# A change to a kernel

A Trainium2 kernel in raw Bass. Each change is traced through the code before it is run; then its result is given, and at the end why.

## The inputs

From the reference program:

~~~python
kernel_name = 'mk_gnn_preln_d4_gnn_r8_c3aec7'
~~~

The reference program's inputs, by name, type and shape:

~~~text
x: float32 [1250, 512]
src: int32 [20000]
dst: int32 [20000]
edge_type_2: int32 [20000]
node_vec1: float32 [1250, 1]
L0_gnn_f_w1: float32 [64, 16]
L0_gnn_f_b1: float32 [16]
L0_gnn_f_w2: float32 [16, 16]
L0_gnn_f_b2: float32 [16]
L0_gnn_s1_w: float32 [4, 16, 512]
L0_gnn_s1_b: float32 [4, 512]
L0_gnn_b1_w: float32 [4, 16, 512]
L0_gnn_b1_b: float32 [4, 512]
L0_gnn_wq: float32 [4, 512, 512]
L0_gnn_bq: float32 [4, 512]
L0_gnn_wk: float32 [4, 512, 512]
L0_gnn_bk: float32 [4, 512]
L0_gnn_wv: float32 [4, 512, 512]
L0_gnn_bv: float32 [4, 512]
L0_gnn_wo: float32 [4, 512, 512]
L0_gnn_bo: float32 [4, 512]
L0_gnn_s2_w: float32 [4, 16, 512]
L0_gnn_s2_b: float32 [4, 512]
L0_gnn_b2_w: float32 [4, 16, 512]
L0_gnn_b2_b: float32 [4, 512]
L0_gnn_m_w1: float32 [4, 512, 512]
L0_gnn_m_b1: float32 [4, 512]
L0_gnn_m_w2: float32 [4, 512, 512]
L0_gnn_m_b2: float32 [4, 512]
L1_gnn_wc: float32 [512, 512]
L1_gnn_wn: float32 [512, 512]
L1_gnn_bias: float32 [512]
L2_gnn_basis1: float32 [30, 512, 512]
L2_gnn_att1: float32 [2, 30]
L2_gnn_gate_w1: float32 [2, 512, 1]
L2_gnn_root1: float32 [512, 512]
L2_gnn_bias1: float32 [512]
L2_gnn_basis2: float32 [30, 512, 512]
L2_gnn_att2: float32 [2, 30]
L2_gnn_gate_w2: float32 [2, 512, 1]
L2_gnn_root2: float32 [512, 512]
L2_gnn_bias2: float32 [512]
L3_gnn_label: int32 [1]
L3_gnn_W1_l: float32 [512, 512]
L3_gnn_W1_r: float32 [512, 512]
L3_gnn_b1: float32 [512]
L3_gnn_W2_l: float32 [512, 512]
L3_gnn_W2_r: float32 [512, 512]
L3_gnn_b2: float32 [512]
~~~

## The kernel

This version passes the check below. Parts that the changes do not touch are left out, as marked.

~~~python
from contextlib import ExitStack
import numpy as np
import concourse.bass as bass
from concourse import mybir
F32, F32R, F16, BF16 = mybir.dt.float32, mybir.dt.float32r, mybir.dt.float16, mybir.dt.bfloat16
I32 = mybir.dt.int32
ALU, ACT, AX = mybir.AluOpType, mybir.ActivationFunctionType, mybir.AxisListType
N, D, E = 1250, 512, 20000
P = 125
T = N // P
KD = D // 128
HEADS, BLOCKS, BASES = 4, 4, 30
DH = D // HEADS
COND, FREQS = 16, 32
EC = E // P
BUCKETS = 2 * T
RUNS = 4
PLACE = T * N + 12
GROUP, STEPS = 512, 4
GROUPS = (E + BUCKETS * (GROUP - 1)) // GROUP
SLOTS = GROUPS * STEPS
QUARTER = 314
HALF = 2 * QUARTER
HALVES = (0, N - HALF)
COLS = ((0, 418), (418, 416), (834, 416))
WIDE = ((0, 512), (512, 512), (1024, 226))
EPS = 1e-5
BIG = 1.0e30
PREP = (10, 20, 30)
COND_AT = (40, 43, 46)
PARTS = {None: range(6), 0: range(0, 1), 1: range(1, 4), 2: range(4, 6), 3: range(2, 6)}
TILES_BEFORE = (4, 7)
POST_BANKS = (4, 5, 2, 6, 7)
EARLY, LATE = 18, 12
class Job:
    def __init__(self, slot, full, reuse, emptied):
        self.slot, self.full, self.reuse, self.emptied = slot, full, reuse, emptied
class Walk:
    def __init__(self):
        self.n = 0
    def take(self):
        n, self.n = self.n, self.n + 1
        return Job(n % 2, n + 1, n // 2 or None, n // 2 + 1)
def at(i, per, k):
    return i * per + k
def plan_block(w):
    g = {"proj": {}, "mrow": {}, "den": {}, "out": {}}
    def project(h, part=None):
        if h < HEADS:
            g["proj"].setdefault(h, []).extend(w.take() for _ in PARTS[part])
    def max_row(h):
        if h < HEADS:
            g["mrow"][h] = [w.take() for _ in range(3)]
# ... lines 54 to 73 left out
LIN_PER_BLOCK = _w.n
class PostWalk:
    def __init__(self):
        self.n = 0
    def take(self):
        n, self.n = self.n, self.n + 1
        k = len(POST_BANKS)
        return Job(n % k, n + 1, n // k or None, n // k + 1)
def plan_post():
    w, g = PostWalk(), {}
    def tiles(*names):
        for name in names:
            g[name] = [w.take() for _ in range(T)]
    def woven(*names):
        for name in names:
            g[name] = []
        for _ in range(T):
            for name in names:
                g[name].append(w.take())
# ... lines 93 to 99 left out
    woven(("mean3", 1), ("self3", 1))
    return g
NORM1, NORM2, TURN2, NORM3, TURN3 = range(5)
POST_NORM = {NORM1: 2 * BLOCKS, NORM2: 2 * BLOCKS + 1, NORM3: 2 * BLOCKS + 2}
MIX = ([(n, (0, 1)) for n in range(80)] + [(n, (0,)) for n in range(80, BASES * KD)]
       + [(n, (1,)) for n in range(80, BASES * KD)])
class Score:
    def __init__(self, n, kind, h, j, before):
        self.n, self.slot, self.kind, self.h, self.j, self.before = n, n % 2, kind, h, j, before
def plan_scores():
    out, last = [], [None, None]
    def add(kind, h, j):
        s = Score(len(out), kind, h, j, last[len(out) % 2])
        last[s.slot] = s
        out.append(s)
    for j in range(2 * T):
        add("max", 0, j)
    for h in range(HEADS):
        for j in range(2 * T):
            add("exp", h, j)
            if h + 1 < HEADS:
                add("max", h + 1, j)
    return out
SCORES = {(s.kind, s.h, s.j): s for s in plan_scores()}
SCORES_PER_BLOCK = len(SCORES)
EXPS = MAXES = HEADS * 2 * T
def build(nc, a, out):
    stack = ExitStack()
    with stack:
        def sem(name):
            return stack.enter_context(nc.semaphore(name))
        def sb_in(ctx):
            return lambda name, shape, dt: ctx.enter_context(nc.sbuf_tensor(name, shape, dt))
        sb = sb_in(stack)
        mixed_d = nc.dram_tensor("mixed_d", (2, D, D), F32, kind="Internal").ap()
        gate_rows_d = nc.dram_tensor("gate_rows_d", (2, 2, D), F32, kind="Internal").ap()
        ct2_d = nc.dram_tensor("ct2_d", (N, N), F16, kind="Internal").ap()
        crow_d = nc.dram_tensor("crow_d", (N, N), F16, kind="Internal").ap()
        x = sb("x", [P, T, D], F32)
        yT = sb("yT", [128, KD, N], F32)
        big = sb("big", [128, T * D], F32)
        vrow = big[0:P, :].rearrange("p (t d) -> p t d", d=D)
        hidT = big[:, 0:KD * N].rearrange("p (k n) -> p k n", n=N)
        w = [sb(f"w{s}", [128, KD, D], F32) for s in range(3)]
        ident = sb("ident", [128, 128], F32)
# ... lines 145 to 158 left out
        ps = stack.enter_context(nc.psum_tensor("ps", [128, 8 * 512], F32))
        def in_banks(p, c0):
            return ps[0:p, c0:c0 + 1024].rearrange("p (b n) -> p b n", n=512)[:, :, 0:QUARTER]
        def in_quarters(rows):
            return rows.rearrange("p (b n) -> p b n", n=QUARTER)
        def lin_ps(job, parts, n, c0=0):
            return ps[0:parts, 3072 + 512 * job.slot + c0:3072 + 512 * job.slot + c0 + n]
        def post_ps(job, parts, n, c0=0):
            b = 512 * POST_BANKS[job.slot] + c0
            return ps[0:parts, b:b + n]
        def score_ps(slot):
            return in_banks(P, slot * 1024)
        o_ps = ps[:, 2048:3072]
        o_halves = in_banks(128, 2048)
        def scale_ps(t):
            return ps[0:P, (t % 2) * 1024:(t % 2) * 1024 + D]
        def turn_ps(t):
            return ps[:, (t % 2) * 1024 + 512:(t % 2) * 1024 + 1024].rearrange("p (k n) -> p k n", k=KD)
# ... lines 177 to 196 left out
        crow_copied = sem("crow_copied")
# ... lines 198 to 223 left out
        score_full = sem("score_full")
        exp_done = sem("exp_done")
        shifted = sem("shifted")
# ... lines 227 to 229 left out
        pv_done = sem("pv_done")
        psum_done = sem("psum_done")
# ... lines 232 to 239 left out
        def turned_counts(s):
            return prob[:].rearrange("p s n -> p (s n)").bitcast(F16)[:, (s % 3) * N:(s % 3 + 1) * N]
# ... lines 242 to 244 left out
        def per_node_rows(dt, half):
            return typed[:, half * (PLACE // 2):(half + 1) * (PLACE // 2)].bitcast(dt)[:, 0:T * N].rearrange("p (t n) -> p t n", n=N)
# ... lines 247 to 308 left out
        sm("qk_hi_end", [P, 5000 - (T - 1) * D], F32)
        lite_ring = sm("lite_ring", [128, 4, D], F32)
        sm("qk_lo_end", [P, 2504 - 4 * D], F32)
        lite_acc = sm("lite_acc", [128, 2, D], F32)[:]
        mlp.close()
        att = ExitStack()
        sl = sb_in(att)
        qk_hi = sl("qk_hi", [128, 2, 2, N], F32R)
        qk_lo = sl("qk_lo", [128, 2, 2, N], F32R)
        prob = sl("prob", [P, 3, HALF], F32)
        pacc = sl("pacc", [P, N], F32)
        oT = sl("oT", [128, N], F32)
        xn = pacc[:, 0:2 * D].rearrange("p (s d) -> p s d", d=D)
        y = prob[:].rearrange("p s n -> p (s n)")[:, 0:2 * D].rearrange("p (s d) -> p s d", d=D)
        skip_x_last = prob[:].rearrange("p s n -> p (s n)")[:, 2 * D:3 * D]
        junk = pacc[:].bitcast(F16)[:, 0:N]
        cw = sl("cw", [128, 4, D], F32R)
        stage = oT[:, 0:2 * D].rearrange("p (a d) -> p a d", d=D)
        shift = sl("shift", [P, N], F32)
        bias_r = sl("bias_r", [P, D], F32R)
        two_rows = sl("two_rows", [P, P], F32R)
        bcol = sl("bcol", [128, 3, KD], F32)
        mxp = sl("mxp", [P, T, 2], F32)
        nmx = sl("nmx", [P, T], F32R)
        mx = sl("mx", [P, T], F32)
        ident_r = sl("ident_r", [P, P + 1], F32R)
        rden = sl("rden", [P, T], F32)
        att.close()
        keep.close()
        post = ExitStack()
        so = sb_in(post)
        so("ct_place", [P, PLACE], F16)
        py = so("py", [P, 2, D], F32)
        pieces = so("pieces", [P, 2, T, D], F32R)
        counts_r = so("counts_r", [P, 2, T, P], F32R)
        ct2 = so("ct2", [P, T, N], F16)
        agg_all = so("agg", [128, T * D], F32)
# ... lines 346 to 390 left out
        def _(sp):
# ... lines 392 to 399 left out
            for layer in range(2):
                for r in range(2):
                    sp.dma_start(gate_rows_d[layer, r, :].rearrange("(k p) -> k p", p=128),
                                 a["gate_w"].rearrange("p (a k r) -> a r k p", a=2, r=2)[layer, r, :, :],
                                 allow_slow_non_contiguous=True).then_inc(gate_rows_out, 16)
            sp.wait_ge(payload_ready, 1)
            sp.dma_start(noise, a["node_vec1"].partition_broadcast(2 * FREQS)).then_inc(phase_ready, 16)
# ... lines 407 to 410 left out
            def load_block(i):
                sp.dma_start(brow[:], a["brow"][i].partition_broadcast(P)).then_inc(blkc_in, 16)
                sp.dma_start(bcol[:].rearrange("p k c -> p (k c)"), a["bcol"][i]).then_inc(blkc_in, 16)
            def load_second_matrices(i):
                sp.wait_ge(cw_ready, at(i, 2, 1))
                sp.dma_start(stage, a["cw2"][i]).then_inc(stage_in, 16)
# ... lines 417 to 425 left out
            for i in range(BLOCKS):
                g = plan_block(walk)
                def load(s, name, j):
                    sp.dma_start(w[s][:], a[name][j].rearrange("(k p) n -> p k n", p=128)).then_inc(w_in[s], 16)
# ... lines 430 to 434 left out
                def basis_chunks(b0, b1):
                    for b in range(b0, b1):
                        u = i * BASES + b
                        if u >= 4:
                            sp.wait_ge(lite_used, u - 3)
                        sp.dma_start(lite_ring[:, u % 4, :], a["basis1"][b, i * 128:(i + 1) * 128, :]).then_inc(lite_in[u % 4], 16)
                sp.wait_ge(score_full, at(i, SCORES_PER_BLOCK, SCORES_PER_BLOCK))
                if i == BLOCKS - 1:
                    sp.wait_ge(pv_done, at(i, EXPS, EXPS))
                    sp.wait_ge(psum_done, at(i, EXPS, EXPS))
                    sp.dma_start(skip_x, a["x"][0:(T - 1) * P, :].rearrange("(t p) d -> p t d", p=P)).then_inc(skip_in, 16)
                    sp.dma_start(skip_x_last, a["x"][(T - 1) * P:T * P, :]).then_inc(skip_in, 16)
# ... lines 447 to 501 left out
        def _(pool):
            def drained_inc(s):
                nc.gpsimd.drain().then_inc(s, 1)
# ... lines 505 to 539 left out
            def stack_matrices(ln, loads):
                pool.wait_ge(stage_in, loads)
                mine = cw[:, 2 * ln:2 * ln + 2, :]
                nc.gpsimd.tensor_tensor(mine, stage, zcol[:].unsqueeze(1).to_broadcast([128, 2, D]), ALU.add)
                nc.gpsimd.drain()
                for rows in (slice(32, 64), slice(96, 128)):
                    nc.gpsimd.tensor_tensor(mine[rows], stage[rows], mine[rows].bitcast(F32), ALU.subtract)
                    nc.gpsimd.drain()
# ... lines 548 to 562 left out
            def tile_powers(k):
                for t in range(T):
                    pool.wait_ge(tile_var, k * T + t + 1)
                    nc.gpsimd.tensor_tensor(rstd[:, t:t + 1], var[:, t:t + 1], mhalf[:, t:t + 1], ALU.pow).then_inc(tile_rstd, 1)
            for i in range(BLOCKS):
                for half in range(2):
# ... lines 569 to 583 left out
                    for h in range(HEADS):
                        for j in range(2 * T):
# ... lines 586 to 588 left out
                            p0 = c0 - HALVES[j // T]
                            pool.wait_ge(prob_ready, at(i, EXPS, n + 1))
                            if j == 0 and h:
                                pool.wait_ge(sums_read, at(i, HEADS, h))
                            if j % T == 0:
                                nc.gpsimd.tensor_tensor(pacc[:, c0:c0 + nn], prob[:, n % 3, p0:p0 + nn],
                                                        zcol[0:P, :].to_broadcast([P, nn]), ALU.add).then_inc(psum_done, 1)
                            else:
                                pool.wait_ge(psum_done, at(i, EXPS, n))
                                nc.gpsimd.tensor_tensor(pacc[:, c0:c0 + nn], pacc[:, c0:c0 + nn], prob[:, n % 3, p0:p0 + nn],
                                                        ALU.add).then_inc(psum_done, 1)
            g = plan_post()
            def late_load(dst_, src_, job, signal):
                pool.wait_ge(post_full, job.full)
                nc.gpsimd.dma_start(dst_, src_).then_inc(signal, 16)
            def matrix(name):
                return a[name].rearrange("(k p) n -> p k n", p=128)
            def count_rows(d):
                return d.rearrange("(t p) n -> p t n", p=P)
# ... lines 608 to 622 left out
        def _(dve):
            V = nc.vector
            def statistics(count):
                V.drain()
                for t in range(T):
                    V.bn_stats(stats[:, t % 2, :], x[:, t, :])
                    V.drain()
                    V.bn_aggr(mv[:, t, :], stats[:, t % 2, :])
                V.drain()
                V.tensor_scalar(var[:], mv[:, :, 1], EPS, None, ALU.add).then_inc(var_ready, 1)
                dve.wait_ge(rstd_ready, count)
                V.scalar_tensor_tensor(out=nmr[:], in0=mv[:, :, 0], scalar=-1.0, in1=rstd[:],
                                       op0=ALU.mult, op1=ALU.mult).then_inc(norm_ready, 1)
# ... lines 636 to 716 left out
            def first_norm():
                dve.wait_ge(pre_in, 80)
                statistics(1)
                dve.wait_ge(phase_ready, 16)
                V.tensor_scalar(turns, noise, freq[:], 1.0 / 16.0, ALU.mult, ALU.mult)
                V.drain()
                V.tensor_scalar(turns, turns, quarter[:], None, ALU.add)
                V.drain()
                V.tensor_scalar(whole, turns, 12582912.0, -12582912.0, ALU.add, ALU.add)
                V.drain()
                V.tensor_tensor(turns, turns, whole, ALU.subtract)
                V.drain().then_inc(emb_ready, 1)
            def finish_silu():
                dve.wait_ge(zexp_ready, 1)
                V.tensor_scalar(zexp, zexp, 1.0, None, ALU.add)
                V.drain()
                V.reciprocal(zexp, zexp)
                V.drain()
                V.tensor_tensor(silu, z, zexp, ALU.mult)
                V.drain().then_inc(silu_ready, 1)
            for _ in range(3):
                walk.take()
            cj = [walk.take() for _ in range(3)]
            def cond_low(n):
                (c0, nn), job = COLS[n], cj[n]
                dve.wait_ge(cond_hi, n + 1)
                V.scalar_tensor_tensor(out=condS[64:128, c0:c0 + nn],
                                       in0=ps[64:128, 3072 + 512 * job.slot:3072 + 512 * job.slot + nn],
                                       scalar=fb2[64:128, :], in1=condS[64:128, c0:c0 + nn].bitcast(F32),
                                       op0=ALU.add, op1=ALU.subtract).then_inc(lin_empty[job.slot], 1)
            dve.wait_ge(edge_placed, EC)
            V.tensor_copy(es[:].rearrange("p a s -> p (a s)"), o_ps[:, 0:2 * SLOTS])
            V.memset(condS[:, N:N + 2].bitcast(F32), 0.0)
            V.memset(two_rows[:].bitcast(F32), 0.0)
            V.memset(ident_r[:].bitcast(F32), 0.0)
            V.drain()
            V.tensor_copy(ident_r[:, 0:P], ident[0:P, 0:P])
            V.memset(two_rows[0:1, :].bitcast(F32), 1.0)
            V.memset(two_rows[32:33, :].bitcast(F32), 1.0)
            V.drain().then_inc(blk_done, 1)
            for g in range(GROUPS):
                if g >= 2:
                    dve.wait_ge(onehot_used, STEPS * (g - 1))
                V.tensor_tensor(onehot_dst[:, g % 2, :, :], col_iota[:, 0:P].unsqueeze(1).to_broadcast([128, STEPS, P]),
                                es[:, 1, g * STEPS:(g + 1) * STEPS].unsqueeze(2).to_broadcast([128, STEPS, P]), ALU.is_equal)
                for j in range(STEPS):
                    n = g * STEPS + j
                    if n >= 4:
                        dve.wait_ge(onehot_used, n - 3)
                    V.tensor_scalar(onehot_src[:, n % 4, :], col_iota[:], es[:, 0, n:n + 1], None, ALU.is_equal).then_inc(onehot_ready, 1)
                if g == PREP[0]:
                    first_norm()
                if g == PREP[2]:
                    finish_silu()
                if g - 2 in COND_AT:
                    cond_low(COND_AT.index(g - 2))
            dve.wait_ge(x0_ready, T)
            def add_counts(t):
                if t == 0:
                    dve.wait_ge(bucket_placed, GROUPS)
                V.tensor_tensor(ct[:, t, :], ct[:, t, :], typed1[:, t, :], ALU.add).then_inc(ct_ready, 1)
            def mask_row(s):
                dve.wait_ge(crow_copied, s + 1)
                if s % 2 == 0:
                    dve.wait_ge(ct2_out[s // 2], 16)
                V.tensor_scalar(mneg[:, s, :], turned_counts(s), 0.0, -BIG, ALU.is_equal, ALU.mult).then_inc(mneg_ready, 1)
            def tile_statistics(t):
                V.drain()
                V.bn_stats(stats[:, t % 2, :], x[:, t, :])
                V.drain()
                V.bn_aggr(mv[:, t, :], stats[:, t % 2, :])
                V.drain()
                V.tensor_scalar(var[:, t:t + 1], mv[:, t, 1:2], EPS, None, ALU.add).then_inc(tile_var, 1)
            def tile_shift(k, t):
                dve.wait_ge(tile_rstd, k * T + t + 1)
                V.scalar_tensor_tensor(out=nmr[:, t:t + 1], in0=mv[:, t, 0:1], scalar=-1.0, in1=rstd[:, t:t + 1],
                                       op0=ALU.mult, op1=ALU.mult).then_inc(tile_norm, 1)
            def tile_scale(k, t):
                n = k * T + t
                dve.wait_ge(scale_full, n + 1)
                dve.wait_ge(xn_ready, n + 1)
                if t >= 2:
                    dve.wait_ge(turn_full, n - 1)
                V.scalar_tensor_tensor(out=y[:, t % 2, :], in0=scale_ps(t), scalar=1.0, in1=xn[:, t % 2, :],
                                       op0=ALU.add, op1=ALU.mult).then_inc(scaled_ready, 1)
            def norm_tiles(k, update, beside=None):
                for t in range(T + 2):
                    if t < T:
                        update(t)
                        tile_statistics(t)
                    if 1 <= t <= T:
                        tile_shift(k, t - 1)
                    if t >= 2:
                        tile_scale(k, t - 2)
                    if t < T and beside is not None:
                        beside(t)
            norm_tiles(0, lambda t: None)
            for i in range(BLOCKS):
                g = plan_block(walk)
                def low_parts(h, part=None, beside=None):
                    for n in PARTS[part]:
                        job = g["proj"][h][n]
                        which, (c0, nn) = n // 3, COLS[n % 3]
                        if beside is not None and n:
                            beside(n - 1)
                        dve.wait_ge(hi_ready, at(i, 6 * HEADS, 6 * h + n + 1))
                        V.scalar_tensor_tensor(out=qk_lo[:, h % 2, which, c0:c0 + nn], in0=lin_ps(job, 128, nn),
                                               scalar=bcol[:, which, h:h + 1],
                                               in1=qk_hi[:, h % 2, which, c0:c0 + nn].bitcast(F32),
                                               op0=ALU.add, op1=ALU.subtract).then_inc(lin_empty[job.slot], 1)
                def masked_max(h, j):
                    s = SCORES["max", h, j]
                    t, c0 = j // 2, HALVES[j % 2]
                    dve.wait_ge(score_full, at(i, SCORES_PER_BLOCK, s.n + 1))
                    V.tensor_tensor_reduce(out=score_ps(s.slot), in0=score_ps(s.slot), in1=in_quarters(mneg[:, t, c0:c0 + HALF]),
                                           scale=1.0, scalar=-BIG, op0=ALU.add, op1=ALU.max,
                                           accum_out=mxp[:, t, j % 2:j % 2 + 1]).then_inc(max_done, 1)
                def negate_max(h):
                    V.drain()
                    V.tensor_tensor(mx[:], mxp[:, :, 0], mxp[:, :, 1], ALU.max)
                    V.drain()
                    V.tensor_scalar(nmx[:], mx[:], -1.0, None, ALU.mult)
                    V.drain().then_inc(neg_max_ready, 1)
                def two_counts(n):
                    add_counts(2 * n)
                    add_counts(2 * n + 1)
# ... lines 843 to 861 left out
                    dve.wait_ge(edges_counted, 2)
                    V.tensor_tensor(per_out, per_out, edges_out[:, :, 1], ALU.add)
                    V.tensor_scalar(per_in[:], per_in[:], 1.0, None, ALU.max)
                    V.drain()
                    V.reciprocal(per_out, per_out)
                    V.reciprocal(per_in[:], per_in[:])
                def add_out(h, t):
                    job = g["out"][h][t]
                    dve.wait_ge(lin_full, job.full)
                    V.scalar_tensor_tensor(out=x[:, t, :], in0=lin_ps(job, P, D), scalar=rden[:, t:t + 1],
                                           in1=x[:, t, :], op0=ALU.mult, op1=ALU.add).then_inc(lin_empty[job.slot], 1)
                def shift_scores(h, j):
                    s, n = SCORES["exp", h, j], h * 2 * T + j
                    c0 = HALVES[j // T]
                    dve.wait_ge(score_full, at(i, SCORES_PER_BLOCK, s.n + 1))
                    if n >= 3:
                        dve.wait_ge(pv_done, at(i, EXPS, n - 2))
                        dve.wait_ge(psum_done, at(i, EXPS, n - 2))
                    V.tensor_tensor(in_quarters(prob[:, n % 3, :]), score_ps(s.slot), in_quarters(shift[:, c0:c0 + HALF]),
                                    ALU.add).then_inc(shifted, 1)
                if i == 0:
                    for b in range(3):
                        dve.wait_ge(crow_out[b], 16 * len(range(b, T, 3)))
                for h in range(HEADS):
                    if h == 1:
                        dve.wait_ge(xbias_done, i + 1)
                    for job in g["mrow"][h][-2:]:
                        dve.wait_ge(lin_empty[job.slot], job.emptied)
                    for j in range(2 * T):
                        n = h * 2 * T + j
                        t, c0, nn = j % T, HALVES[j // T], HALF
                        shift_scores(h, j)
                        if h + 1 < HEADS:
                            masked_max(h + 1, j)
                        dve.wait_ge(exp_done, at(i, EXPS, n + 1))
                        V.scalar_tensor_tensor(out=prob[:, n % 3, 0:nn], in0=prob[:, n % 3, 0:nn], scalar=BIG,
                                               in1=ct[:, t, c0:c0 + nn], op0=ALU.min, op1=ALU.mult).then_inc(prob_ready, 1)
                        if h and 1 <= j <= T:
                            add_out(h - 1, j - 1)
                    if h + 1 < HEADS:
                        negate_max(h + 1)
                    if h + 2 < HEADS:
                        low_parts(h + 2, 0)
                        low_parts(h + 2, 1)
                    job = g["den"][h]
                    dve.wait_ge(lin_full, job.full)
                    V.tensor_scalar(rden[:], lin_ps(job, P, T), 1.0e-30, None, ALU.max).then_inc(lin_empty[job.slot], 1)
                    V.drain()
                    V.reciprocal(rden[:], rden[:])
                    V.drain().then_inc(sums_read, 1)
                    if h + 2 < HEADS:
                        low_parts(h + 2, 2)
                def mix_lite(b0, b1):
                    for b in range(b0, b1):
                        u = i * BASES + b
                        dve.wait_ge(lite_in[u % 4], 16 * (u // 4 + 1))
                        for r in range(2):
                            scale = att_w[:, r, b:b + 1]
                            if b == 0:
                                V.tensor_scalar(lite_acc[:, r, :], lite_ring[:, u % 4, :], scale, None, ALU.mult)
                            else:
                                V.scalar_tensor_tensor(out=lite_acc[:, r, :], in0=lite_ring[:, u % 4, :], scalar=scale,
                                                       in1=lite_acc[:, r, :], op0=ALU.mult, op1=ALU.add)
# ... lines 925 to 939 left out
                def add_down(t):
                    job = g["down"][t]
                    dve.wait_ge(lin_full, job.full)
                    V.tensor_tensor(x[:, t, :], x[:, t, :], lin_ps(job, P, D), ALU.add).then_inc(lin_empty[job.slot], 1)
                def mix_at(t):
                    late = BASES - EARLY
                    mix_lite(EARLY + late * t // T, EARLY + late * (t + 1) // T)
# ... lines 947 to 978 left out
            def add_row(row, t, read):
                dve.wait_ge(row_ready, read + t + 1)
                return V.tensor_tensor(x[:, t, :], x[:, t, :], brow[:, row, :], ALU.add)
            def split_rows(jobs, scale, extra, beside=None):
                for t, job in enumerate(jobs):
                    split[0] += 1
# ... lines 985 to 995 left out
                    mix(extra)
            def add_to(rows, t, job, scale=None):
                dve.wait_ge(post_full, job.full)
                if scale is None:
                    return V.tensor_tensor(rows[:, t, :], rows[:, t, :], post_ps(job, P, D), ALU.add)
                return V.scalar_tensor_tensor(out=rows[:, t, :], in0=post_ps(job, P, D), scalar=scale, in1=rows[:, t, :],
                                              op0=ALU.mult, op1=ALU.add)
            def gate_logits(layer, t):
                dve.wait_ge(row_ready, T * (NORM2, TURN2)[layer] + t + 1)
                if t == 0:
                    dve.wait_ge(gate_rows_in[layer], 16)
                for r in range(2):
                    V.tensor_tensor_reduce(out=ps[0:P, 0:D], in0=py[:, t % 2, :], in1=gate_row[layer][:, r, :],
                                           scale=1.0, scalar=0.0, op0=ALU.mult, op1=ALU.add,
                                           accum_out=gate[:, t, r:r + 1])
                    last = V.drain()
                last.then_inc(gate_read, 1)
            def gates(layer):
                dve.wait_ge(gate_exp, layer + 1)
                V.tensor_scalar(gate[:], gate[:], 1.0, None, ALU.add)
                V.drain()
                V.reciprocal(gate[:], gate[:])
                V.drain().then_inc(gate_ready, 1)
# ... lines 1019 to 1035 left out
            def one_relation(t):
                if t == 0:
                    dve.wait_ge(counts_ready, T)
                    dve.wait_ge(ct2_in, 16)
                for k in range(2 * t, min(2 * t + 2, T)):
                    V.tensor_tensor(ct[:, k, :], ct[:, k, :], ct2[:, k, :], ALU.subtract).then_inc(ct0_ready, 1)
# ... lines 1042 to 1056 left out
            for r in range(2):
                split_rows(g["msg", 1, r], lambda t: gate[:, t, r:r + 1], 0 if r else 2,
                           None if r else lambda t: add_row(2, t, T).then_inc(pbias_done, 1))
                V.drain()
                for t, job in enumerate(g["agg", 1, r]):
# ... lines 1062 to 1088 left out
        def _(act):
            A = nc.scalar
# ... lines 1091 to 1096 left out
            for g in range(GROUPS):
                act.wait_ge(*((group_full, g) if g else (onehot_used, STEPS)))
                if g >= RUNS:
                    act.wait_ge(bucket_placed, g - RUNS + 1)
                A.activation(run[:, g % RUNS, :], ps[0:P, (g % 2) * 1536:(g % 2) * 1536 + N], ACT.Copy).then_inc(run_ready, 1)
                if g + 1 < GROUPS:
                    A.activation(carry[:, (g + 1) % 2, :], ident16[:], ACT.Copy, scale=same[0:P, g:g + 1]).then_inc(carry_ready, 1)
                if g == PREP[0]:
                    act.wait_ge(norm_ready, 1)
                    for t in range(T):
                        A.activation(x[:, t, :], x[:, t, :], ACT.Relu, bias=nmr[:, t:t + 1], scale=rstd[:, t:t + 1]).then_inc(x0_ready, 1)
                    act.wait_ge(emb_ready, 1)
                    A.activation(emb, turns, ACT.Sin, scale=6.2831850)
                    A.drain().then_inc(emb_ready, 1)
                if g == PREP[1]:
# ... lines 1112 to 1114 left out
                    A.drain()
                    A.activation(zexp, z, ACT.Exp, scale=-1.0).then_inc(zexp_ready, 1)
                if g in COND_AT:
                    (c0, nn), job = COLS[COND_AT.index(g)], cj[COND_AT.index(g)]
                    act.wait_ge(lin_full, job.full)
                    A.activation(condS[:, c0:c0 + nn], lin_ps(job, 128, nn), ACT.Identity, bias=fb2[:]).then_inc(cond_hi, 1)
            def copy_turned(s):
                act.wait_ge(crow_ps_full, s + 1)
                if s >= 3:
                    act.wait_ge(crow_out[s % 3], 16 * (s // 3))
                    act.wait_ge(mneg_ready, s - 2)
                src_ps = o_ps[0:P, :].bitcast(F16)
                for t0, nt in ((0, 8), (8, T - 8)):
                    last = A.activation(turned_counts(s)[:, t0 * P:(t0 + nt) * P].rearrange("p (t n) -> p t n", n=P),
                                        src_ps[:, t0 * 128:t0 * 128 + nt * (P + 1)].rearrange("p (t n) -> p t n", n=P + 1)[:, :, 0:P],
                                        ACT.Copy, accum_out=edges_out[:, s, t0 // 8:t0 // 8 + 1])
                last.then_inc(crow_copied, 1)
            def norm(k):
                for t in range(T + 1):
                    if t < T:
                        act.wait_ge(tile_norm, k * T + t + 1)
                        if t >= 2:
                            act.wait_ge(scaled_ready, k * T + t - 1)
                        A.activation(xn[:, t % 2, :], x[:, t, :], ACT.Identity, bias=nmr[:, t:t + 1],
                                     scale=rstd[:, t:t + 1]).then_inc(xn_ready, 1)
                    if t:
                        act.wait_ge(turn_full, k * T + t)
                        A.activation(yT[:, :, (t - 1) * P:t * P], turn_ps(t - 1)[:, :, 0:P], ACT.Copy).then_inc(turned_ready, 1)
            norm(0)
            for i in range(BLOCKS):
                g = plan_block(walk)
                act.wait_ge(blkc_in, at(i, 32, 32))
                def high_parts(h, part=None):
                    for n in PARTS[part]:
                        job = g["proj"][h][n]
                        which, (c0, nn) = n // 3, COLS[n % 3]
                        act.wait_ge(lin_full, job.full)
                        A.activation(qk_hi[:, h % 2, which, c0:c0 + nn], lin_ps(job, 128, nn), ACT.Identity,
                                     bias=bcol[:, which, h:h + 1]).then_inc(hi_ready, 1)
                def max_row(h):
                    for n, job in enumerate(g["mrow"][h]):
                        t0, t1 = 4 * n, min(4 * n + 4, T)
                        act.wait_ge(lin_full, job.full)
                        A.activation(shift[:, t0 * P:t1 * P].rearrange("o (t n) -> o t n", n=P),
                                     lin_ps(job, P, (t1 - t0) * (P + 1)).rearrange("o (t n) -> o t n", n=P + 1)[:, :, 0:P],
                                     ACT.Copy).then_inc(lin_empty[job.slot], 1)
                def copy_o(h, half):
                    act.wait_ge(pv_done, at(i, EXPS, h * 2 * T + (half + 1) * T))
                    if h == 0 and half == 0:
                        act.wait_ge(cw_ready, at(i, 2, 2))
                    if h and half == 0:
                        act.wait_ge(lin_full, g["out"][h - 1][-1].full)
                    if half:
                        act.wait_ge(o_copied, at(i, 2 * HEADS, 2 * h + 1))
                    A.activation(in_quarters(oT[:, HALVES[half]:HALVES[half] + HALF]), o_halves, ACT.Copy).then_inc(o_copied, 1)
                if i == 0:
                    act.wait_ge(bucket_placed, GROUPS)
                high_parts(0)
                A.activation(bias_r[:], brow[:, 2, :], ACT.Copy).then_inc(bias_hi, 1)
                if i == 0:
                    for t in range(T):
                        copy_turned(t)
                        A.activation(junk, ct[:, t, :], ACT.Copy, accum_out=per_in[:, t:t + 1])
                        A.drain()
                    A.drain().then_inc(edges_counted, 2)
                high_parts(1, 0)
                high_parts(1, 1)
                max_row(0)
                high_parts(1, 2)
                for h in range(HEADS):
                    for j in range(2 * T):
                        n = h * 2 * T + j
                        act.wait_ge(shifted, at(i, EXPS, n + 1))
                        A.activation(prob[:, n % 3, :], prob[:, n % 3, :], ACT.Exp, scale=DH ** -0.5).then_inc(exp_done, 1)
                        if j == T:
                            copy_o(h, 0)
                    if h + 2 < HEADS:
                        high_parts(h + 2, 0)
                    copy_o(h, 1)
                    if h + 2 < HEADS:
                        high_parts(h + 2, 1)
                    if h + 1 < HEADS:
                        max_row(h + 1)
                    if h + 2 < HEADS:
                        high_parts(h + 2, 2)
                act.wait_ge(sums_read, at(i, HEADS, HEADS))
                norm(2 * i + 1)
                for n, job in enumerate(g["up"]):
                    k, (c0, nn) = n % KD, COLS[n // KD]
                    act.wait_ge(lin_full, job.full)
                    A.activation(hidT[:, k, c0:c0 + nn], lin_ps(job, 128, nn), ACT.Relu,
                                 bias=bcol[:, 2, k:k + 1]).then_inc(lin_empty[job.slot], 1)
                    if n == 5 and i + 1 < BLOCKS:
                        act.wait_ge(stage_in, at(i, 32, 48))
                        A.activation(cw[:, 0:2, :], stage, ACT.Copy).then_inc(cw_hi, 1)
# ... lines 1210 to 1212 left out
            def row(stream, t, src_, func, ready, first):
                n = T * stream + t
                act.wait_ge(ready, first + t + 1)
                if n >= 2:
                    act.wait_ge(rows_turned, n - 1)
                if stream in (NORM2, TURN2) and t >= 2:
                    act.wait_ge(gate_read, T * (stream == TURN2) + t - 1)
                if stream in POST_NORM:
                    A.activation(py[:, t % 2, :], src_[:, t, :], func, bias=nmr[:, t:t + 1],
                                 scale=rstd[:, t:t + 1]).then_inc(row_ready, 1)
                else:
                    A.activation(py[:, t % 2, :], src_[:, t, :], func).then_inc(row_ready, 1)
            def copy_row(stream, t, to):
                act.wait_ge(rows_turned, T * stream + t + 1)
                A.activation(to[:, :, t * P:(t + 1) * P], turn_ps(t)[:, :, 0:P], ACT.Copy).then_inc(rows_copied, 1)
            converted = []
            def convert_counts(counts, gathers, t):
                n = len(converted)
                if n >= 2:
                    act.wait_ge(post_full, converted[n - 2].full)
                A.activation(counts_r[:, n % 2, :, :], counts[:, :, t * P:(t + 1) * P], ACT.Copy).then_inc(counts_ready, 1)
                converted.append(gathers[t])
            def high_parts_and_counts(jobs, counts, gathers, scale=None, rows=None, signal=None):
                for t, job in enumerate(jobs):
                    act.wait_ge(post_full, job.full)
                    A.activation(pieces[:, 0, t, :], post_ps(job, P, D), ACT.Copy,
                                 scale=1.0 if scale is None else scale(t)).then_inc(first_piece, 1)
                    if t >= T - 3 and t < T - 1:
                        if t == T - 3 and signal is not None:
# ... lines 1242 to 1253 left out
            def gate_power(layer):
                act.wait_ge(gate_read, T * (layer + 1))
                A.activation(gate[:].rearrange("p t r -> p (t r)"), gate[:].rearrange("p t r -> p (t r)"), ACT.Exp, scale=-1.0)
                A.drain().then_inc(gate_exp, 1)
                act.wait_ge(gate_ready, layer + 1)
            def normed(stream):
                return tile_norm, T * POST_NORM[stream]
# ... lines 1261 to 1279 left out
        def _(pe):
            mm = nc.tensor.matmul
            walk = Walk()
            def reuse(job):
                if job.reuse is not None:
                    pe.wait_ge(lin_empty[job.slot], job.reuse)
            jb, jt = walk.take(), walk.take()
            pe.wait_ge(consts_set, 1)
            pe.wait_ge(ecount_ready, 1)
            mm(lin_ps(jb, P, BUCKETS), tri[:], cnt[:], start=True, stop=True).then_inc(lin_full, 1)
            mm(lin_ps(jt, 128, BUCKETS), ones_sq[:], cnt[:], start=True, stop=True).then_inc(lin_full, 1)
            hj = [walk.take() for _ in range(3)]
            cj = [walk.take() for _ in range(3)]
# ... lines 1293 to 1297 left out
            for g in range(GROUPS):
# ... lines 1299 to 1314 left out
                if g == PREP[1]:
                    pe.wait_ge(pre_in, 80)
                    pe.wait_ge(emb_ready, 2)
                    for (c0, nn), job in zip(COLS, hj):
                        reuse(job)
                        mm(lin_ps(job, COND, nn), fw1[:], emb[:, c0:c0 + nn], start=True, stop=True).then_inc(lin_full, 1)
                if g in COND_AT:
                    pe.wait_ge(silu_ready, 1)
                    (c0, nn), job = COLS[COND_AT.index(g)], cj[COND_AT.index(g)]
                    reuse(job)
                    mm(lin_ps(job, 128, nn), fw2[:], silu[:, c0:c0 + nn], start=True, stop=True).then_inc(lin_full, 1)
            pe.wait_ge(run_ready, GROUPS)
            def turn_counts(s):
                if s:
                    pe.wait_ge(crow_copied, s)
                dst_ps = o_ps[0:P, :].bitcast(F16)
                for t in range(T):
                    if s == 0:
                        pe.wait_ge(ct_ready, t + 1)
                    c0 = t * (P + 1) if t < 8 else 1024 + (t - 8) * (P + 1)
                    last = nc.tensor.transpose(dst_ps[:, c0:c0 + P], ct[:, t, s * P:(s + 1) * P], ident16[:])
                last.then_inc(crow_ps_full, 1)
            def row_product(job, lhs, t, weight):
                reuse(job)
                for k in range(KD):
                    last = mm(lin_ps(job, P, D), lhs[:, k, t * P:(t + 1) * P], weight[:, k, :],
                              start=(k == 0), stop=(k == KD - 1))
                last.then_inc(lin_full, 1)
            def col_product(job, lhs, chunk, weight, m):
                c0, nn = COLS[chunk]
                reuse(job)
                for k in range(KD):
                    last = mm(lin_ps(job, 128, nn), weight[:, k, m * 128:(m + 1) * 128], lhs[:, k, c0:c0 + nn],
                              start=(k == 0), stop=(k == KD - 1))
                last.then_inc(lin_full, 1)
            def norm_scale(k, t):
                ln = k % 2
                mm(scale_ps(t), condS[:, t * P:(t + 1) * P], cw[:, 2 * ln, :], start=True, stop=True).then_inc(scale_full, 1)
            def norm_turn(k, t):
                ln, n = k % 2, k * T + t
                pe.wait_ge(scaled_ready, n + 1)
                if t >= 2:
                    pe.wait_ge(turned_ready, n - 1)
                for c in range(KD):
                    o = turn_ps(t)[:, c, 0:P + 1]
                    mm(o, cw[:, 2 * ln + 1, c * 128:(c + 1) * 128], condS[:, t * P:(t + 1) * P + 1],
                       start=True, stop=False)
                    last = mm(o[:, 0:P], y[:, t % 2, c * 128:(c + 1) * 128], ident[0:P, 0:P], start=False, stop=True)
                last.then_inc(turn_full, 1)
# ... lines 1364 to 1380 left out
            def first_products(i, g):
                def product(n):
                    if n == 0:
                        pe.wait_ge(w_in[1], at(i, 32, 16))
                    col_product(g["proj"][0][n], yT, n, w[1], 0)
                return product
            def turn(stream, t):
                n = T * stream + t
                pe.wait_ge(row_ready, n + 1)
                if n >= 2:
                    pe.wait_ge(rows_copied, n - 1)
                for k in range(KD):
                    last = nc.tensor.transpose(turn_ps(t)[:, k, 0:P], py[:, t % 2, k * 128:(k + 1) * 128], ident[0:P, 0:P])
                last.then_inc(rows_turned, 1)
            blocks = [plan_block(walk) for _ in range(BLOCKS)]
            norm_tiles(0, lambda t: None, first_products(0, blocks[0]))
            for i in range(BLOCKS):
                g = blocks[i]
                def project(h, part=None):
                    for n in PARTS[part]:
                        if h == 0 and n == 3:
                            pe.wait_ge(w_in[2], at(i, 32, 16))
                        col_product(g["proj"][h][n], yT, n % 3, w[1 + n // 3], h)
                def projected(h):
                    for job in g["proj"][h][-2:]:
                        pe.wait_ge(lin_empty[job.slot], job.emptied)
                def slot_free(s):
                    if s.before is not None:
                        b = s.before
                        if b.kind == "max":
                            pe.wait_ge(max_done, at(i, MAXES, b.h * 2 * T + b.j + 1))
                        else:
                            pe.wait_ge(shifted, at(i, EXPS, b.h * 2 * T + b.j + 1))
                def max_scores(h, j):
                    s = SCORES["max", h, j]
                    t = j // 2
                    slot_free(s)
                    for b in range(2):
                        c0 = HALVES[j % 2] + b * QUARTER
                        last = mm(score_ps(s.slot)[:, b, :], qk_hi[:, h % 2, 0, t * P:(t + 1) * P],
                                  qk_hi[:, h % 2, 1, c0:c0 + QUARTER], start=True, stop=True)
                    last.then_inc(score_full, 1)
                def exp_scores(h, j):
                    s = SCORES["exp", h, j]
                    t = j % T
                    slot_free(s)
                    rows = slice(t * P, (t + 1) * P)
                    hi, lo = qk_hi[:, h % 2, :, :], qk_lo[:, h % 2, :, :]
                    for b in range(2):
                        c0 = HALVES[j // T] + b * QUARTER
                        cols = slice(c0, c0 + QUARTER)
                        o = score_ps(s.slot)[:, b, :]
                        mm(o, hi[:, 1, rows], hi[:, 0, cols], start=True, stop=False)
                        mm(o, hi[:, 1, rows], lo[:, 0, cols], start=False, stop=False)
                        last = mm(o, lo[:, 1, rows], hi[:, 0, cols], start=False, stop=True)
                    last.then_inc(score_full, 1)
                def weighted_values(h, j):
                    n, t = h * 2 * T + j, j % T
                    pe.wait_ge(prob_ready, at(i, EXPS, n + 1))
                    if t == 0 and n >= T:
                        pe.wait_ge(o_copied, at(i, 2 * HEADS, n // T))
                    for b in range(2):
                        last = mm(o_halves[:, b, :], vrow[:, t, h * DH:(h + 1) * DH],
                                  prob[:, n % 3, b * QUARTER:(b + 1) * QUARTER],
                                  start=(t == 0), stop=(t == T - 1))
                    last.then_inc(pv_done, 1)
                def max_row(h):
                    pe.wait_ge(neg_max_ready, at(i, HEADS, h + 1))
                    for n, job in enumerate(g["mrow"][h]):
                        reuse(job)
                        tiles = range(4 * n, min(4 * n + 4, T))
                        for t in tiles:
                            last = mm(lin_ps(job, P, P + 1, (t - 4 * n) * (P + 1)), nmx[:, t:t + 1].to_broadcast([P, P]), ident_r[:],
                                      start=True, stop=True)
                        last.then_inc(lin_full, 1)
                project(0, 3)
                pe.wait_ge(w_in[0], at(i, 32, 16))
                for t, job in enumerate(g["v"]):
                    if i == 0 and t == 0:
                        turn_counts(0)
                    row_product(job, yT, t, w[0])
# ... lines 1462 to 1473 left out
                def attended(h, t):
                    job = g["out"][h][t]
                    reuse(job)
                    mm(lin_ps(job, P, D), oT[:, t * P:(t + 1) * P], w[0][:, h, :], start=True, stop=True).then_inc(lin_full, 1)
                for h in range(HEADS):
                    for j in range(2 * T):
# ... lines 1480 to 1501 left out
                    reuse(job)
                    pe.wait_ge(psum_done, at(i, EXPS, (h + 1) * 2 * T))
                    for t in range(T):
                        last = mm(lin_ps(job, P, 1, t), pacc[:, t * P:(t + 1) * P], ones_f[0:P, 0:1], start=True, stop=True)
# ... lines 1506 to 1509 left out
                def up(n):
                    if n == 0:
                        pe.wait_ge(w_in[1], at(i, 32, 32))
                    col_product(g["up"][n], yT, n // KD, w[1], n % KD)
# ... lines 1514 to 1520 left out
                def down(t):
                    job = g["down"][t]
                    reuse(job)
                    mm(lin_ps(job, P, D), two_rows[:], bias_r[:], start=True, stop=False)
                    for k in range(KD):
                        last = mm(lin_ps(job, P, D), hidT[:, k, t * P:(t + 1) * P], w[2][:, k, :],
                                  start=False, stop=(k == KD - 1))
                    last.then_inc(lin_full, 1)
# ... lines 1529 to 1537 left out
            def post_reuse(job):
                if job.reuse is not None:
                    pe.wait_ge(post_empty[job.slot], job.reuse)
                elif job.slot >= 3:
                    for before in blocks[-1]["down"][-2:]:
                        pe.wait_ge(lin_empty[before.slot], before.emptied)
            def post_product(job, lhs, t, weight):
                post_reuse(job)
                for k in range(KD):
                    last = mm(post_ps(job, P, D), lhs[:, k, t * P:(t + 1) * P], weight[:, k, :],
                              start=(k == 0), stop=(k == KD - 1))
                last.then_inc(post_full, 1)
            def products(name, lhs, weight, stream, first_late):
                for t, job in enumerate(g[name]):
                    if stream is not None:
                        pe.wait_ge(rows_copied, T * stream + t + 1)
                    post_product(job, lhs, t, weight)
                    if stream is not None and t < 2 and T + t - 2 >= first_late:
                        turn(stream, T + t - 2)
# ... lines 1557 to 1608 left out
def kernel(**inputs):
# ... lines 1610 to 1649 left out
    aps = {k: nc.dram_tensor("in_" + k, v.shape, mybir.dt.from_np(v.dtype), kind="ExternalInput").ap()
           for k, v in arrays.items()}
    out = nc.dram_tensor("out", (N, D), F32, kind="ExternalOutput").ap()
# ... lines 1653 to 1655 left out
~~~

## The check

Each version is built for the chip and then run in the instruction-level simulator with its race detector on. The run must end, and the outputs must be finite and agree with the reference within bounds. A version can fail by a data race, a semaphore race, a deadlock, NaN or inf, wrong values, a read of memory that it has not written, or a refusal by the build. The simulator fills memory that was never written with NaN and refuses most reads of bytes that still belong to an earlier tile.

## Change 1, to the kernel above

~~~diff
--- before.py
+++ after.py
@@ -123,6 +123,14 @@
 SCORES = {(s.kind, s.h, s.j): s for s in plan_scores()}
 SCORES_PER_BLOCK = len(SCORES)
 EXPS = MAXES = HEADS * 2 * T
+def subtracted(h, j):
+    return h == HEADS - 1 or (h > 0 and j < T) or j % 2 == 0
+SHIFT_NO = {}
+for _h in range(HEADS):
+    for _j in range(2 * T):
+        if subtracted(_h, _j):
+            SHIFT_NO[_h, _j] = len(SHIFT_NO) + 1
+SHIFTS = len(SHIFT_NO)
 def build(nc, a, out):
     stack = ExitStack()
     with stack:
@@ -324,7 +332,8 @@
         junk = pacc[:].bitcast(F16)[:, 0:N]
         cw = sl("cw", [128, 4, D], F32R)
         stage = oT[:, 0:2 * D].rearrange("p (a d) -> p a d", d=D)
-        shift = sl("shift", [P, N], F32)
+        shift = sl("shift", [P, N], F32R)
+        first_row = sl("first_row", [P, P], F32R)
         bias_r = sl("bias_r", [P, D], F32R)
         two_rows = sl("two_rows", [P, P], F32R)
         bcol = sl("bcol", [128, 3, KD], F32)
@@ -749,8 +758,10 @@
             V.memset(condS[:, N:N + 2].bitcast(F32), 0.0)
             V.memset(two_rows[:].bitcast(F32), 0.0)
             V.memset(ident_r[:].bitcast(F32), 0.0)
+            V.memset(first_row[:].bitcast(F32), 0.0)
             V.drain()
             V.tensor_copy(ident_r[:, 0:P], ident[0:P, 0:P])
+            V.memset(first_row[0:1, :].bitcast(F32), 1.0)
             V.memset(two_rows[0:1, :].bitcast(F32), 1.0)
             V.memset(two_rows[32:33, :].bitcast(F32), 1.0)
             V.drain().then_inc(blk_done, 1)
@@ -877,7 +888,7 @@
                     if n >= 3:
                         dve.wait_ge(pv_done, at(i, EXPS, n - 2))
                         dve.wait_ge(psum_done, at(i, EXPS, n - 2))
-                    V.tensor_tensor(in_quarters(prob[:, n % 3, :]), score_ps(s.slot), in_quarters(shift[:, c0:c0 + HALF]),
+                    V.tensor_tensor(in_quarters(prob[:, n % 3, :]), score_ps(s.slot), in_quarters(shift[:, c0:c0 + HALF].bitcast(F32)),
                                     ALU.add).then_inc(shifted, 1)
                 if i == 0:
                     for b in range(3):
@@ -890,7 +901,8 @@
                     for j in range(2 * T):
                         n = h * 2 * T + j
                         t, c0, nn = j % T, HALVES[j // T], HALF
-                        shift_scores(h, j)
+                        if subtracted(h, j):
+                            shift_scores(h, j)
                         if h + 1 < HEADS:
                             masked_max(h + 1, j)
                         dve.wait_ge(exp_done, at(i, EXPS, n + 1))
@@ -1184,8 +1196,17 @@
                 for h in range(HEADS):
                     for j in range(2 * T):
                         n = h * 2 * T + j
-                        act.wait_ge(shifted, at(i, EXPS, n + 1))
-                        A.activation(prob[:, n % 3, :], prob[:, n % 3, :], ACT.Exp, scale=DH ** -0.5).then_inc(exp_done, 1)
+                        if subtracted(h, j):
+                            act.wait_ge(shifted, at(i, SHIFTS, SHIFT_NO[h, j]))
+                            A.activation(prob[:, n % 3, :], prob[:, n % 3, :], ACT.Exp, scale=DH ** -0.5).then_inc(exp_done, 1)
+                        else:
+                            s = SCORES["exp", h, j]
+                            act.wait_ge(score_full, at(i, SCORES_PER_BLOCK, s.n + 1))
+                            if n >= 3:
+                                act.wait_ge(pv_done, at(i, EXPS, n - 2))
+                                act.wait_ge(psum_done, at(i, EXPS, n - 2))
+                            A.activation(in_quarters(prob[:, n % 3, :]), score_ps(s.slot), ACT.Exp,
+                                         scale=DH ** -0.5).then_inc(exp_done, 1)
                         if j == T:
                             copy_o(h, 0)
                     if h + 2 < HEADS:
@@ -1410,7 +1431,10 @@
                         if b.kind == "max":
                             pe.wait_ge(max_done, at(i, MAXES, b.h * 2 * T + b.j + 1))
                         else:
-                            pe.wait_ge(shifted, at(i, EXPS, b.h * 2 * T + b.j + 1))
+                            if subtracted(b.h, b.j):
+                                pe.wait_ge(shifted, at(i, SHIFTS, SHIFT_NO[b.h, b.j]))
+                            else:
+                                pe.wait_ge(exp_done, at(i, EXPS, b.h * 2 * T + b.j + 1))
                 def max_scores(h, j):
                     s = SCORES["max", h, j]
                     t = j // 2
@@ -1432,7 +1456,9 @@
                         o = score_ps(s.slot)[:, b, :]
                         mm(o, hi[:, 1, rows], hi[:, 0, cols], start=True, stop=False)
                         mm(o, hi[:, 1, rows], lo[:, 0, cols], start=False, stop=False)
-                        last = mm(o, lo[:, 1, rows], hi[:, 0, cols], start=False, stop=True)
+                        last = mm(o, lo[:, 1, rows], hi[:, 0, cols], start=False, stop=subtracted(h, j))
+                        if not subtracted(h, j):
+                            last = mm(o, first_row[:], shift[:, cols], start=False, stop=True)
                     last.then_inc(score_full, 1)
                 def weighted_values(h, j):
                     n, t = h * 2 * T + j, j % T
~~~

### Trace

1. The hunks in order.
 - `subtracted(h, j)`, `SHIFT_NO` and `SHIFTS` split the exp jobs into DVE-subtracted ones and PE-shifted ones.
 - `shift` becomes F32R, and `first_row` [125,125] F32R is allocated between `shift` and `bias_r`.
 - DVE memsets `first_row`: all 0.0, drain, then row 0 to 1.0.
 - `shift_scores` bitcasts `shift` to F32.
 - DVE skips `shift_scores` where `subtracted` is false.
 - ACT waits on renumbered `shifted`, or waits on `score_full`, `pv_done` and `psum_done` and takes Exp straight from PSUM into `prob`.
 - PE `slot_free` waits on renumbered `shifted` or on `exp_done`.
 - `exp_scores` adds a fourth matmul that reads `first_row` and `shift`.

2. Counting. T=10, so j runs 0..19. Head 0 subtracts even j: 10. Heads 1 and 2 subtract j=0..9 and 10,12,14,16,18: 15 each. Head 3 subtracts all 20. SHIFTS = 60.
 DVE walks h then j, the same order as SHIFT_NO, and increments once per subtracted pair. (0,0)→1, (0,2)→2, (0,18)→10, (1,0)→11, (3,19)→60. Block 1 starts at 60, and `at(1, 60, 1)` = 61 is its first increment. Both printed waiters use this numbering. Omitted lines may hold another `shifted` wait, which is not judged here.

3. Score slots. Max (0,j) takes n=0..19. Then exp(0,0)=20, max(1,0)=21, exp(0,1)=22, and so on: through heads 0 to 2, exp is always slot 0 (banks 0,1) and max slot 1 (banks 2,3). Head 3 takes n=140..159, alternating slots.
 All PE-shifted jobs lie in heads 0 to 2, so ACT reads banks 0,1 while DVE's `masked_max` is in banks 2,3. Can PE write banks 0,1 under ACT's read? exp(0,2) has before=(0,1), unsubtracted, so PE waits `exp_done` ≥ 2, the count ACT posts on finishing (0,1). exp(3,0), n=140, has before=(2,19) and waits for `exp_done` ≥ 60. exp(3,1) has before=max(3,19) and waits on `max_done`. In the other direction ACT waits `score_full` ≥ 23 for (0,1), posted by the last matmul of both quarters. No same-bank pair is left open.

4. PE now reads `shift`, which ACT writes in `max_row`. Does PE know it is written? The first such read is exp(0,1). It first waits for `shifted` ≥ 1, DVE's (0,0) subtraction. DVE had passed `for job in g["mrow"][h][-2:]: dve.wait_ge(lin_empty...)` before that, which covers both slots and so all three copies. In head 1 the first reader is j=11, whose before is (1,10), subtracted under head 1's waits. Head 2 is the same, and a middle trip such as (0,9) comes later on the same PE queue. The chain ACT→DVE→PE covers the read-after-write.

5. Can ACT overwrite `shift` for head 1 while PE still reads head 0's? The last PE read is in exp(0,19), and its final matmul carries `score_full`. ACT waits for that count before Exp (0,19), and `max_row(1)` comes later on ACT. DVE's last read in head 0 is (0,18), and ACT waited for `shifted` ≥ 10. Head 3 is all subtracted, so ACT has waited for 60 before the next block. Closed by those two waits.

6. `prob` slots. For n=3, ACT waits `pv_done` ≥ 1 and `psum_done` ≥ 1, i.e. job 0's readers, the last users of slot 0. n=19 waits for 17, i.e. job 16, also slot 1. DVE's in-place write of job n-3 precedes `prob_ready`, which those readers waited for.
 For n=1 there is no pv wait. Who used those bytes before? In block 0 they are `turned_counts`, read by the crow DMA and by DVE. DVE waits on all three `crow_out` before (0,0), and ACT waited on `shifted` ≥ 1 already. In later blocks they are `y`, read by PE turns that precede PE's scores, and written by DVE before its (0,0) subtraction. DVE reads the Exp result after `exp_done` ≥ n+1. All ordered.

7. Does the new PE wait on `exp_done` close a cycle? exp(0,2) needs Exp(0,1), which needs `score_full` 23 and Exp(0,0), both behind earlier PE work. exp(h,12) needs Exp(h,11), which sits behind `copy_o(h, 0)`, and that needs `pv_done` through j=9 and, for h≥1, `lin_full` of out[h-1][9]. Previously exp(h,12) needed pv only through j=8, through `shifted`. PE must therefore have issued weighted_values(h,9) and attended(h-1,9) before exp_scores(h,12).
 The interleaving lines are left out. A lookahead of one or two satisfies the first; DVE's `add_out(h-1, j-1)` at j=10 fits attended(9) being issued near there. exp(1,0) needs Exp(0,19), which comes before `copy_o(0,1)` on ACT, so that wait is free of it. weighted_values(h,10) waits on copy_o(h,0), which ACT does at j=10, ahead of its j=13 wait for pv of j=10. No cycle appears in printed lines.

8. Values. `mrow` gives out[m,n] = sum_k nmx[k,t]·ident_r[k,n] = nmx[n,t], the same in each of the 125 rows. `nmx` is F32R, so storing the product as F32R should lose nothing further. `first_row` holds ones in partition 0 only, so its product is shift[0,col] on every output row, with the other rows 0 times a finite number. Columns run to 622+628=1250, so every shift column read is written (mrow tiles 0-3, 4-7, 8-9). The negative max is added, as DVE does. Both paths use the same shift per query column, so the softmax ratio holds. Masked entries that come out large from exp meet `min BIG` then times ct, as on the DVE path.

9. Accumulation flags. start=True on the first matmul clears the bank's bits on the written quadrants, the rest accumulate; the two quarters sit in separate banks (b·512). Third matmul stop=False, fourth stop=True. By the Trainium skill's PSUM page, stop has no effect on the bits anyway. K changes from 128 to 125 rows with the same 125×314 output: 1256 bytes, within a bank.

10. Legality. Stationary F32R [125,125] matches `two_rows`, the moving operand is F32R with an even width 314 and even offsets 0, 314, 622, 936. ACT reads PSUM and writes SBUF as [125,2,314], legal. `first_row` is zeroed, drained, its row 0 set, drained, before any PE use; DVE's (0,0) `shifted` is later on that queue.

11. Placement. `first_row` adds 500 bytes and moves `bias_r`, `two_rows`, `ident_r` and the small columns up. It is written before the edge groups and must survive them. Do earlier-phase buffers overlap the old `bias_r` bytes, which were written only later? Those allocations are in the left-out lines 247 to 308, so neither this nor the space total can be formed. `lite_ring` and `lite_acc` are placed against `qk_hi` and `qk_lo`, ahead of the insertion, so they do not move.

12. Weighing. No printed line yields a fault. The riskiest new access is PE's read of `shift` at exp(0,1), closed by `slot_free`'s wait for DVE's first `shifted`. What remains open is the overlay of `first_row` with unseen early buffers, and PE's hidden interleaving. The forecast is that the version should pass.

Verdict before the run: it passes the check (chance of passing: 75 in 100).

### Result

The version passed the check. It also gave the right result on a Trainium2 chip.

## Why change 1 passed

A near version failed with a data race:

~~~text
RaceCondition: Single-core race (core 0)
WRITE(prob) without proper synchronization with prior op READ(prob) that updates crow_out0 to 64, but this WRITE only waited on crow_out0 >= 48. The prior op is SDMA packets on HWDGE queue of SP (qSPDynamicHW) engines 0,1,2,3,4 (#35 on engine 0).
Prior Instruction I-101 :  SP DMACopy wait:S[crow_copied]>=10 out=[dt.float16@crow_d_set+1406250:[[1250, 125], [1, 1250]]] in=[dt.float16@prob_set:[[3768, 125], [1, 1250]]] queue=qSPDynamicHW mode=Copy oob_is_err=True cce_op=AluOpType.bypass single_packet=False ant_dge_precooked=True  update:S[crow_out0]+=16
[cut]
~~~

From that version to this one:

~~~diff
--- before.py
+++ after.py
@@ -125,5 +125,5 @@
 EXPS = MAXES = HEADS * 2 * T
 def subtracted(h, j):
-    return h == HEADS - 1 or (h > 0 and j < T) or j % 2 == 1
+    return h == HEADS - 1 or (h > 0 and j < T) or j % 2 == 0
 SHIFT_NO = {}
 for _h in range(HEADS):
~~~

Taking the subtraction away from DVE also takes away DVE's waits, so the first write of `prob` in block 0 is the weak place. Those bytes are also `turned_counts`, which SP copies to `crow_d`. Only DVE waits for all these copies: `dve.wait_ge(crow_out[b], 16 * len(range(b, T, 3)))`, which for b=0 is 64 (rows 0, 3, 6, 9). ACT's own last wait on that semaphore is in `copy_turned(9)`: `16 * (s // 3)` = 48.

Here `j % 2 == 0` makes (0,0) subtracted. ACT's first Exp waits for `shifted` ≥ 1, which DVE posts after its `crow_out` waits, and the direct Exp for (0,1) follows in ACT's stream.

With `j % 2 == 1`, (0,0) goes directly from PSUM. ACT waits only for `score_full`, since n < 3 skips the other two waits. The message fits: I-101 waits for `crow_copied` ≥ 10 and takes `crow_out0` to 64, while the write had waited only for ≥ 48. The writer is cut from the message; it is likely ACT's Exp for (0,0), whose slot 0 overlaps the bytes of row 9. The rule comes from the message and the code: before an engine writes a buffer again, it must know that a DMA that reads it is complete, here through that DMA's own full semaphore count, directly or through a chain.

The trace in hindsight. The forecast was right. Step 6 decided it: it named the `crow` DMA as the earlier reader of `prob` and closed it with DVE's `crow_out` waits and ACT's `shifted` ≥ 1. The near version's message confirms that this is the place that breaks. Step 12 ranked the `shift` read at exp(0,1) first instead; step 4 closes that by the same (0,0) subtraction. The recounts hold: 60 shifts, n = 140 to 159 for head 3, `score_full` 23, `exp_done` 60.

Step 7 rested on the left-out PE interleaving and step 11 on left-out allocations; the pass settles both doubts for the simulator, and the chip gave the right result in its run.

To carry over. When a buffer's first write moves to another engine, list the waits the old writer had passed earlier in its stream, including those for DMAs that read an alias of the buffer, and check that the new writer's first trip is chained behind their full counts.
